# Gated cross-attention followed by a routed mixture-of-experts feed-forward block

A Trainium2 kernel in raw Bass, and a series of changes to it. Each change is traced through the code, then its result is given.

The kernel pipelines 16 batches through units k from -2 to 15, each of 12 steps. A unit computes softmax and value products for batch k, row maxima and V for batch k + 1, transposed context, K and Q for batch k + 2, and the attention output of batch k - 1. PE writes three rotating PSUM banks in `ring`, the double-buffered transposed scores in `st`, and the value sums in `pv`. ACT does the exponentials and most PSUM copies, DVE the maxima and low-order halves, Pool `p_lo`, the placing of `onehot`, and `blocks`, and SP the DMAs. Explicit semaphore counts order the engines, with `ring_free` guarding each `ring` bank by the semaphore of its previous user, and the expert feed-forward follows the units.

## The inputs

The reference program's inputs, by name, type and shape:

~~~text
x: float32 [16, 56, 128]
ctx_1024: float32 [16, 1500, 128]
mask_BxSxS2_if1: int32 [16, 56, 1500]
g_xattn: float32 [1]
g_ffn: float32 [1]
L0_xattn_qw: float32 [128, 128]
L0_xattn_qb: float32 [128]
L0_xattn_kw: float32 [128, 128]
L0_xattn_kb: float32 [128]
L0_xattn_vw: float32 [128, 128]
L0_xattn_vb: float32 [128]
L0_xattn_ow: float32 [128, 128]
L0_xattn_ob: float32 [128]
L0_ffn_gate_w: float32 [128, 8]
L0_ffn_bias: float32 [8]
L0_ffn_up_w: float32 [8, 128, 512]
L0_ffn_up_b: float32 [8, 512]
L0_ffn_down_w: float32 [8, 512, 128]
L0_ffn_down_b: float32 [8, 128]
L0_ffn_sw_up: float32 [128, 512]
L0_ffn_sb_up: float32 [512]
L0_ffn_sw_down: float32 [512, 128]
L0_ffn_sb_down: float32 [128]
~~~

## The kernel

This version passes the check below. Parts that the changes do not touch are left out, as marked.

~~~python
from contextlib import ExitStack
import numpy as np
import concourse.bass as bass
from concourse import mybir
ALU = mybir.AluOpType
ACT = mybir.ActivationFunctionType
F32 = mybir.dt.float32
F16 = mybir.dt.float16
I32 = mybir.dt.int32
AX = mybir.AxisListType
P = 128
B, S, D, H = 16, 56, 128, 16
DH = D // H
NK = 1500
KT = 12
KLAST = NK - (KT - 1) * P
PAIRS = H // 2
QW = 2 * S
HQ = H * S
RT = HQ // P
TOK = B * S
TT = TOK // P
MROW = 64
ONEROW = 96
QSPLIT = ONEROW - MROW
NR = S + 1
ROWS = MROW + NR
NCH = 3
CH = 512
VW = 2 * DH + 1
V_SCALE = 16.0
P_SCALE = 256.0
WIN = 4
H0 = [min(P * t // S, H - WIN) for t in range(RT)]
BIG = 32768.0
E = 8
NE = E + 1
HID = 4 * D
HC = HID // P
EPS = 1e-5
HALF = TOK // 2
def constants():
# ... lines 43 to 48 left out
    onehot = np.tile(skip.astype(np.float16) * np.float16(BIG), (1, 2 * PAIRS))
    rank = np.tile(np.arange(E, 0, -1, dtype=np.float32), (P, TT))
# ... lines 51 to 58 left out
def flamingo_kernel(nc, d, out):
    with ExitStack() as ctx:
        def sb(name, shape, dt=F32):
            return ctx.enter_context(nc.sbuf_tensor(name, shape, dt))
        def sem(name):
            return ctx.enter_context(nc.semaphore(name))
# ... lines 65 to 136 left out
        k_dram = nc.dram_tensor("k_dram", (2, P, NK), F16, kind="Internal").ap()
        ring = ctx.enter_context(nc.psum_tensor("ring", [P, 3, 512], F32))
        st = ctx.enter_context(nc.psum_tensor("st", [P, 2, 2, 512], F32))
        pv = ctx.enter_context(nc.psum_tensor("pv", [P, 512], F32))
# ... lines 141 to 143 left out
        w_turned w_copied stats_done rstd_var rstd_done ln_done ln_turned ln_copied q_made q_stored
        ctx_turned ctx_copied k_made k_hi_stored k_lo_stored v_made v_stored
        mask_abs_done any_done mask_ready onehot_placed q_blanked q_spread q_hi_done q_built blocks_zeroed v_hi_stored p_hi_done p_lo_done sums_read ones_placed
        q_moved scored max_read max_merged max_turned max_copied
        st_made exps_done pv_done recip_done normed_done blocks_done attn_made attn_stored dve_step
        ffn_consts gates_tanh projected x1_step x1_done ffn_var ffn_ln_done xn_turned xn_copied bias_turned
        bias_copied gate_made score_raw score_done route_step route_done route_turned route_copied
        bias_mixed acc_ready up_made hidden_done down_made mixed out_step out_ready out_stored
        """.split()
        s = {n: sem("s_" + n) for n in names}
        ctx_loaded = [sem(f"s_ctx_loaded{u}") for u in range(2)]
        mask_loaded = [sem(f"s_mask_loaded{u}") for u in range(2)]
        up_loaded = [sem(f"s_up_loaded{u}") for u in range(2)]
        down_loaded = [sem(f"s_down_loaded{u}") for u in range(2)]
        def turn(k, u):
            return k - u + 2
        keys_placed = [sem(f"s_keys_placed{c}") for c in range(NCH)]
        block = ctx.enter_context(nc.Block())
        mr = slice(MROW, ROWS)
        QA, QB = slice(MROW, ONEROW), slice(ONEROW + 1, ROWS)
        def known(k, below):
            return isinstance(k, int) and k < below
        def tile_keys(j):
            return P if j < KT - 1 else KLAST
        def chunk(c):
            return slice(c * CH, min((c + 1) * CH, NK))
        STEPS, done = [], 0
        for others, count in (("V0", 2), ("V1 T0", 1), ("V2 T1", 1), ("K0 T2", 2), ("K1", 2), ("K2", 2),
                              ("A0", 3), ("Q0 Q1", 2), ("", 3), ("", 3), ("", 3), ("M0 M1 -", 0)):
            scores = [("S", done + i) for i in range(count)]
            others = [None if x == "-" else (x[0], int(x[1])) for x in others.split()]
            STEPS.append(scores[:1] + others + scores[1:])
            done += count
        Q_STEP = STEPS.index(next(step for step in STEPS if ("Q", 0) in step))
        ORDER = [slot for step in STEPS for slot in step]
        assert done == PAIRS * NCH and len(ORDER) % 3 == 0
        RING = {slot: i % 3 for i, slot in enumerate(ORDER) if slot}
        KIND = {"V": (1, NCH, "v_stored"), "T": (2, NCH, "ctx_copied"), "K": (2, NCH, "k_lo_stored"),
                "Q": (2, 2, "q_built"), "A": (-1, 1, "attn_stored"), "S": (1, PAIRS * NCH, "max_read"),
                "M": (1, 2, "max_copied")}
        def present(slot, k):
            off = KIND[slot[0]][0]
            return not isinstance(k, int) or 0 <= k + off < B
        def ring_free(pe, k, slot):
            i = ORDER.index(slot)
            while True:
                i -= 3
                if i < 0:
                    i, k = i + len(ORDER), k - 1
                if known(k, -2):
                    return
                if ORDER[i] and present(ORDER[i], k):
                    off, count, name = KIND[ORDER[i][0]]
                    pe.wait_ge(s[name], count * (k + off) + ORDER[i][1] + 1)
                    return
        def sp_load_batch(sp, n):
            k, u = n
            src = d["ctx"][bass.ds(k, 1), :, :]
            sp.dma_start(ctx_raw[:, u, 0:KT - 1, :],
                         src[:, 0:(KT - 1) * P, :].rearrange("b (t p) d -> p (b t) d", p=P)).then_inc(ctx_loaded[u], 16)
            sp.dma_start(ctx_raw[0:KLAST, u, KT - 1, :],
                         src[:, (KT - 1) * P:NK, :].rearrange("b p d -> p (b d)")).then_inc(ctx_loaded[u], 16)
            msk = d["mask"][bass.ds(k, 1), :, :].rearrange("b q k -> q (b k)")
            sp.dma_start(mask_raw[QA, u, :], msk[0:QSPLIT, :]).then_inc(mask_loaded[u], 16)
            sp.dma_start(mask_raw[QB, u, :], msk[QSPLIT:S, :]).then_inc(mask_loaded[u], 16)
        def sp_place(sp, n, c):
            k, u = n
            if not known(k, 2):
                sp.wait_ge(s["st_made"], KT * (k - 2) + 4 * (c + 1))
            for rows in (QA, QB):
                nq = rows.stop - rows.start
                sp.dma_start(keys[rows, u, :, chunk(c)],
                             mask_add[rows, chunk(c)].unsqueeze(1).to_broadcast([nq, PAIRS, chunk(c).stop - c * CH]))\
                    .then_inc(keys_placed[c], 16)
            if c == 0:
                sp.wait_ge(s["k_spilled"], 32 * (k + 1))
            for r in range(4):
                sp.dma_start(keys[16 * r:16 * r + 16, u, :, chunk(c)],
                             k_dram[r % 2, :, chunk(c)].rearrange("(p i) k -> i p k", i=16))\
                    .then_inc(keys_placed[c], 16)
        def sp_unit(sp, b):
            k, u = b
            n = (k + 2, u)
            if not known(k, -2) and not (isinstance(k, int) and k + 2 >= B):
                sp.wait_ge(s["k_lo_stored"], NCH * (k + 3))
                sp.dma_start(k_dram[0], k_hi[:, :]).then_inc(s["k_spilled"], 16)
                sp.dma_start(k_dram[1], k_lo[:, :]).then_inc(s["k_spilled"], 16)
                if not (isinstance(k, int) and (k + 3 >= B or k + 3 < 2)):
                    sp_load_batch(sp, (k + 3, 1 - u))
                for c in range(NCH):
                    sp_place(sp, n, c)
        def pe_ctx_turn(pe, b, c):
            k, u = b
            ring_free(pe, k, ("T", c))
            if c == 0:
                pe.wait_ge(ctx_loaded[u], 16 * turn(k + 2, u))
            for i in range(4):
                j = 4 * c + i
                m = tile_keys(j)
                mm = nc.tensor.transpose(ring[:, RING[("T", c)], i * P:i * P + m],
                                         ctx_raw[0:m, u, j, :], ident[0:m, 0:m])
            mm.then_inc(s["ctx_turned"], 1)
        def pe_k(pe, b, c):
            k, u = b
            ring_free(pe, k, ("K", c))
            pe.wait_ge(s["ctx_copied"], NCH * (k + 2) + c + 1)
            w = chunk(c).stop - c * CH
            nc.tensor.matmul(ring[:, RING[("K", c)], 0:w], w_t[:, 1, :], ctxT[:, chunk(c)],
                             start=True, stop=True).then_inc(s["k_made"], 1)
        def pe_v(pe, b, c):
            k, u = b
            ring_free(pe, k, ("V", c))
            for i in range(4):
                j = 4 * c + i
                m = tile_keys(j)
                mm = nc.tensor.matmul(ring[0:m, RING[("V", c)], i * P:(i + 1) * P], ctxT[:, j * P:j * P + m],
                                      w_t[:, 2, :], start=True, stop=True)
            mm.then_inc(s["v_made"], 1)
        def pe_q_waits(pe, b):
            for g in range(2):
                ring_free(pe, b[0], ("Q", g))
            pe.wait_ge(s["q_blanked"], 2 * (b[0] + 3))
        def pe_q(pe, b, g):
            bank = ring[0:64, RING[("Q", g)], 0:4 * QW].rearrange("r (p h q) -> r p h q", p=4, h=2)
            for i in range(4):
                for h in range(2):
                    mm = nc.tensor.matmul(bank[:, i, h, :], q_any[mr, 4 * g + i, h, :, :].rearrange("q r d -> q (r d)"),
                                          skip[mr, :], start=True, stop=True)
            mm.then_inc(s["q_spread"], 1)
        def pe_score(pe, b, m):
            k, u = b
            c, p = divmod(m, PAIRS)
            w = chunk(c).stop - c * CH
            ring_free(pe, k, ("S", m))
            if m == 0:
                pe.wait_ge(s["q_moved"], k + 2)
            if p == 0:
                pe.wait_ge(keys_placed[c], 96 * (k + 2))
            nc.tensor.matmul(ring[0:QW, RING[("S", m)], 0:w],
                             qrs[0:ROWS, 1 - u, p, :, :].rearrange("r h q -> r (h q)"),
                             keys[0:ROWS, 1 - u, p, chunk(c)], start=True, stop=True).then_inc(s["scored"], 1)
        def pe_max_row(pe, b, g):
            k, u = b
            ring_free(pe, k, ("M", g))
            if g == 0:
                pe.wait_ge(s["max_merged"], k + 2)
            for i in range(4):
                mm = nc.tensor.matmul(ring[ONEROW:ONEROW + 1, RING[("M", g)], i * QW:(i + 1) * QW],
                                      neg_max[:, 4 * g + i:4 * g + i + 1], ident[0:QW, 0:QW], start=True, stop=True)
            mm.then_inc(s["max_turned"], 1)
        def pe_scores_t(pe, b, j):
            k, u = b
            m = tile_keys(j)
            if j == 0:
                pe.wait_ge(s["max_copied"], 2 * (k + 1))
            if j >= 2 or not known(k, 1):
                pe.wait_ge(s["p_hi_done"], KT * k + j - 1)
            for p in range(PAIRS):
                mm = nc.tensor.matmul(st[0:m, j % 2, p // 4, QW * (p % 4):QW * (p % 4 + 1)],
                                      keys[0:ROWS, u, p, j * P:j * P + m],
                                      qrs[0:ROWS, u, p, :, :].rearrange("r h q -> r (h q)"),
                                      start=True, stop=True)
            mm.then_inc(s["st_made"], 1)
        def pe_pv(pe, b, j):
            k, u = b
            m = tile_keys(j)
            pe.wait_ge(s["p_lo_done"], KT * k + j + 1)
            if j == 0:
                pe.wait_ge(s["v_stored"], NCH * (k + 1))
                if not known(k, 1):
                    pe.wait_ge(s["sums_read"], k)
            for t in range(RT):
                for part in (p_hi, p_lo):
                    mm = nc.tensor.matmul(pv_win[:, t, :, :].rearrange("p h w -> p (h w)"),
                                          part[0:m, j % 3, t * P:(t + 1) * P],
                                          v_ext[0:m, u, j, H0[t]:H0[t] + WIN, :].rearrange("p h w -> p (h w)"),
                                          start=(j == 0 and t == 0 and part is p_hi),
                                          stop=(j == KT - 1 and part is p_lo), skip_group_check=True)
            mm.then_inc(s["pv_done"], 1)
        def pe_attn(pe, b):
            k, u = b
            if known(-k if isinstance(k, int) else k, -B + 1):
                pe.wait_ge(s["attn_stored"], B - 1)
            else:
                ring_free(pe, k, ("A", 0))
            pe.wait_ge(s["blocks_done"], k)
            for t in range(RT):
                mm = nc.tensor.matmul(ring[:, RING[("A", 0)], 0:S], blocks[:, t, :], pick[:, t, :],
                                      start=(t == 0), stop=(t == RT - 1))
            mm.then_inc(s["attn_made"], 1)
        PE_SLOT = {"T": pe_ctx_turn, "K": pe_k, "V": pe_v, "S": pe_score, "M": pe_max_row,
                   "Q": pe_q, "A": lambda pe, b, c: pe_attn(pe, b)}
        def attends(k):
            return not isinstance(k, int) or k >= 0
        LAG = 2
        def pe_unit(pe, b):
            k, u = b
            for j in range(KT):
                if attends(k):
                    pe_scores_t(pe, b, j)
                if j == Q_STEP and present(("Q", 0), k):
                    pe_q_waits(pe, b)
                for slot in STEPS[j]:
                    if slot and slot[0] != "M" and present(slot, k):
                        PE_SLOT[slot[0]](pe, b, slot[1])
                if j >= LAG and attends(k):
                    pe_pv(pe, b, j - LAG)
                if j < LAG and attends(k - 1) and not known(k, 1):
                    pe_pv(pe, (k - 1, 1 - u), KT - LAG + j)
            for g in range(2):
                if present(("M", g), k):
                    pe_max_row(pe, b, g)
        def act_ctx(act, b, c):
            k, u = b
            act.wait_ge(s["ctx_turned"], NCH * (k + 2) + c + 1)
            if not known(k, -1):
                act.wait_ge(s["v_made"], NCH * (k + 1) + c + 1)
            w = chunk(c).stop - c * CH
            nc.scalar.activation(ctxT[:, chunk(c)], ring[:, RING[("T", c)], 0:w],
                                 ACT.Copy).then_inc(s["ctx_copied"], 1)
        def act_k_hi(act, b, c):
            k, u = b
            act.wait_ge(s["k_made"], NCH * (k + 2) + c + 1)
            if c == 0 and not known(k, -1):
                for x in keys_placed:
                    act.wait_ge(x, 96 * (k + 2))
            w = chunk(c).stop - c * CH
            nc.scalar.activation(k_hi[:, chunk(c)], ring[:, RING[("K", c)], 0:w], ACT.Identity,
                                 bias=k_bias[:, 0:1]).then_inc(s["k_hi_stored"], 1)
        def v_parts(b, c):
            v = 1 - b[1]
            src = ring[:, RING[("V", c)], :].rearrange("p (n w) -> p n w", w=DH)
            full = 4 if c < NCH - 1 else 3
            dst = v_ext[:, v, 4 * c:4 * c + full, :, :].rearrange("p i h w -> p (i h) w")
            out_ = [(src[:, 0:full * H, :], dst)]
            if c == NCH - 1:
                out_.append((src[0:KLAST, 3 * H:4 * H, :], v_ext[0:KLAST, v, KT - 1, :, :]))
            return out_
        def act_v(act, b, c):
            k, u = b
            act.wait_ge(s["v_made"], NCH * (k + 1) + c + 1)
            if not known(k, 1):
                act.wait_ge(s["pv_done"], KT * (k - 1) + 4 * (c + 1))
            for src, dst in v_parts(b, c):
                op = nc.scalar.activation(dst[:, :, 0:DH], src, ACT.Copy, scale=V_SCALE)
            op.then_inc(s["v_hi_stored"], 1)
        def act_query(act, b):
            k, u = b
            act.wait_ge(s["any_done"], 2 * (k + 3))
            if not known(k, -1):
                act.wait_ge(s["q_spread"], 2 * (k + 2))
            for h in range(2):
                nc.scalar.activation(q_any[mr, :, h, :, h * DH:(h + 1) * DH],
                                     q_all[mr, bass.ds(k + 2, 1), :].rearrange("q b (p d) -> q (b p) d", p=PAIRS)
                                     [:, :, h * DH:(h + 1) * DH].unsqueeze(2).to_broadcast([NR, PAIRS, 4, DH]),
                                     ACT.Copy, scale=any_key[mr, 0:1]).then_inc(s["q_blanked"], 1)
        def act_q_hi(act, b, g):
            k, u = b
            act.wait_ge(s["q_spread"], 2 * (k + 2) + g + 1)
            if not known(k, -1):
                act.wait_ge(s["q_built"], 2 * (k + 1) + g + 1)
            nc.scalar.activation(q_hi[:, g, :], ring[0:64, RING[("Q", g)], 0:4 * QW], ACT.Copy,
                                 scale=lo_row[:, 0:1]).then_inc(s["q_hi_done"], 1)
        def act_attn(act, b):
            k, u = b
            act.wait_ge(s["attn_made"], k)
            nc.scalar.activation(attnT[:, bass.ds((k - 1) * S, S)], ring[:, RING[("A", 0)], 0:S], ACT.Identity,
                                 bias=v_bias[:, 0:1]).then_inc(s["attn_stored"], 1)
        def act_max_row(act, b, g):
            k, u = b
            act.wait_ge(s["max_turned"], 2 * (k + 1) + g + 1)
            nc.scalar.activation(qrs[ONEROW:ONEROW + 1, 1 - u, 4 * g:4 * g + 4, :, :].rearrange("r p h q -> r (p h q)"),
                                 ring[ONEROW:ONEROW + 1, RING[("M", g)], 0:4 * QW],
                                 ACT.Copy).then_inc(s["max_copied"], 1)
        def act_exp(act, b, j):
            k, u = b
            m = tile_keys(j)
            act.wait_ge(s["st_made"], KT * k + j + 1)
            if j >= 3 or not known(k, 1):
                act.wait_ge(s["pv_done"], KT * k + j - 2)
            nc.scalar.activation(probs[0:m, j % 3, :].rearrange("p (h c) -> p h c", h=2),
                                 st[0:m, j % 2, :, 0:HQ // 2], ACT.Exp, bias=p_scale[0:m, 0:1])\
                .then_inc(s["exps_done"], 1)
        def act_exp_hi(act, b, j):
            m = tile_keys(j)
            nc.scalar.activation(p_hi[0:m, j % 3, :].rearrange("p (h c) -> p h c", h=2),
                                 st[0:m, j % 2, :, 0:HQ // 2], ACT.Exp, bias=p_scale[0:m, 0:1])\
                .then_inc(s["p_hi_done"], 1)
        ACT_SLOT = {"T": act_ctx, "K": act_k_hi, "V": act_v,
                    "Q": act_q_hi, "A": lambda act, b, c: act_attn(act, b)}
        def act_unit(act, b):
            k, u = b
            for j in range(KT):
                if j == Q_STEP - 1 and present(("Q", 0), k):
                    act_query(act, b)
                if attends(k):
                    act_exp(act, b, j)
                for slot in STEPS[j]:
                    if slot and slot[0] in ACT_SLOT and present(slot, k):
                        ACT_SLOT[slot[0]](act, b, slot[1])
                if attends(k):
                    act_exp_hi(act, b, j)
            for g in range(2):
                if present(("M", g), k):
                    act_max_row(act, b, g)
        def dve_mask(dve, b):
            k, u = b
            dve.wait_ge(mask_loaded[u], 16 * turn(k + 2, u))
            nc.vector.tensor_reduce(mask_abs[mr, :], mask_raw[mr, u, :], AX.X, ALU.max,
                                    apply_absolute_value=True).then_inc(s["mask_abs_done"], 1)
            dve.wait_ge(s["mask_abs_done"], k + 3)
            if not known(k, -1):
                dve.wait_ge(s["q_blanked"], 2 * (k + 2))
                dve.wait_ge(s["onehot_placed"], k + 2)
            nc.vector.tensor_scalar(any_key[mr, :], mask_abs[mr, :], 0.0, None,
                                    ALU.is_gt).then_inc(s["any_done"], 1)
            dve.wait_ge(s["any_done"], 2 * (k + 2) + 1)
            nc.vector.tensor_scalar(fill[mr, :], any_key[mr, :], -BIG, None, ALU.mult).then_inc(s["any_done"], 1)
            dve.wait_ge(s["any_done"], 2 * (k + 2) + 2)
            if not known(k, -1):
                for x in keys_placed:
                    dve.wait_ge(x, 96 * (k + 2))
            nc.vector.tensor_scalar(mask_add[mr, :], mask_raw[mr, u, :], 0.0, fill[mr, 0:1],
                                    ALU.is_equal, ALU.mult).then_inc(s["mask_ready"], 1)
        def dve_k_lo(dve, b, c):
            k, u = b
            dve.wait_ge(s["k_hi_stored"], NCH * (k + 2) + c + 1)
            w = chunk(c).stop - c * CH
            nc.vector.scalar_tensor_tensor(out=k_lo[:, chunk(c)], in0=ring[:, RING[("K", c)], 0:w],
                                           scalar=k_bias[:, 0:1], in1=k_hi[:, chunk(c)],
                                           op0=ALU.add, op1=ALU.subtract).then_inc(s["k_lo_stored"], 1)
        def dve_v_lo(dve, b, c):
            k, u = b
            dve.wait_ge(s["v_hi_stored"], NCH * (k + 1) + c + 1)
            for src, dst in v_parts(b, c):
                op = nc.vector.scalar_tensor_tensor(out=dst[:, :, DH:2 * DH], in0=src, scalar=V_SCALE,
                                                    in1=dst[:, :, 0:DH], op0=ALU.mult, op1=ALU.subtract)
            op.then_inc(s["v_stored"], 1)
        def dve_q(dve, b, g):
            k, u = b
            dve.wait_ge(s["q_hi_done"], 2 * (k + 2) + g + 1)
            if g == 0 and not known(k, -1):
                dve.wait_ge(s["q_moved"], k + 2)
            nc.vector.tensor_tensor(q_stage[0:64, 4 * g:4 * g + 4, :, :].rearrange("r p h q -> r (p h q)"),
                                    ring[0:64, RING[("Q", g)], 0:4 * QW], q_hi[:, g, :],
                                    ALU.subtract).then_inc(s["q_built"], 1)
        def dve_move_q(dve, b):
            k, u = b
            dve.wait_ge(s["q_built"], 2 * (k + 2))
            dve.wait_ge(s["onehot_placed"], k + 2)
            if not known(k, 1):
                dve.wait_ge(s["st_made"], KT * k)
            nc.vector.tensor_copy(qrs[0:ROWS, 1 - u, :, :, :].rearrange("r p h q -> r (p h q)"),
                                  q_stage[0:ROWS, :, :, :].rearrange("r p h q -> r (p h q)"))\
                .then_inc(s["q_moved"], 1)
        def dve_max(dve, b, m):
            k, u = b
            c, p = divmod(m, PAIRS)
            w = chunk(c).stop - c * CH
            dve.wait_ge(s["scored"], PAIRS * NCH * (k + 1) + m + 1)
            nc.vector.tensor_reduce(max_part[:, p, c:c + 1], ring[0:QW, RING[("S", m)], 0:w], AX.X,
                                    ALU.max).then_inc(s["max_read"], 1)
        def dve_merge_max(dve, b):
            k, u = b
            dve.wait_ge(s["max_read"], PAIRS * NCH * (k + 2))
            if not known(k, 0):
                dve.wait_ge(s["max_turned"], 2 * (k + 1))
            nc.vector.tensor_reduce(neg_max[:, :], max_part[:, :, :], AX.X, ALU.max,
                                    negate=True).then_inc(s["max_merged"], 1)
        def dve_norm(dve, b):
            k, u = b
            dve.wait_ge(s["pv_done"], KT * k)
            nc.vector.reciprocal(recip[:, :], pv_win[:, :, WIN - 1, VW - 1:VW]).then_inc(s["recip_done"], 1)
            nc.vector.tensor_reduce(pv_sum[:, :, :].rearrange("p n w -> p (n w)"),
                                    pv_win[:, :, :, 0:2 * DH].rearrange("p t h (v w) -> p (t h) w v", v=2),
                                    AX.X, ALU.add).then_inc(s["sums_read"], 1)
            dve.wait_ge(s["recip_done"], k)
            dve.wait_ge(s["sums_read"], k)
            if not known(k, 2):
                dve.wait_ge(s["blocks_done"], k - 1)
            nc.vector.tensor_tensor(normed[:, :, :].rearrange("p t (h w) -> p t h w", h=WIN),
                                    pv_sum[:, :, :].rearrange("p (t h) w -> p t h w", t=RT),
                                    recip[:, :].unsqueeze(2).unsqueeze(3).to_broadcast([P, RT, WIN, DH]),
                                    ALU.mult).then_inc(s["normed_done"], 1)
        DVE_SLOT = {"K": dve_k_lo, "S": dve_max, "V": dve_v_lo, "Q": dve_q}
        def dve_unit(dve, b):
            k, u = b
            if present(("V", 0), k):
                dve_move_q(dve, b)
            for j in range(KT):
                if j == 2 and present(("A", 0), k):
                    dve_norm(dve, b)
                if j == 3 and present(("K", 0), k):
                    dve_mask(dve, b)
                for slot in STEPS[j]:
                    if slot and slot[0] in DVE_SLOT and present(slot, k):
                        DVE_SLOT[slot[0]](dve, b, slot[1])
            if present(("S", 0), k):
                dve_merge_max(dve, b)
        def pool_blocks(pool, b):
            k, u = b
            pool.wait_ge(s["normed_done"], k)
            if not known(k, 2):
                pool.wait_ge(s["attn_made"], k - 1)
            for t in range(RT):
                op = nc.gpsimd.tensor_tensor(blocks[:, t, DH * H0[t]:DH * (H0[t] + WIN)], normed[:, t, :],
                                             own[:, t, :], ALU.mult)
            op.then_inc(s["blocks_done"], 1)
        def pool_onehot(pool, b):
            k, u = b
            pool.wait_ge(s["any_done"], 2 * (k + 3))
            if not known(k, -1):
                pool.wait_ge(s["q_moved"], k + 2)
            if attends(k):
                pool.wait_ge(s["p_lo_done"], KT * k + Q_STEP)
            nc.gpsimd.tensor_tensor(q_stage[mr, :, :, :].rearrange("r p h q -> r (p h q)"), onehot[mr, :],
                                    any_key[mr, 0:1].to_broadcast([NR, PAIRS * QW]),
                                    ALU.mult).then_inc(s["onehot_placed"], 1)
        def pool_p_lo(pool, b, j):
            k, u = b
            m = tile_keys(j)
            if j == Q_STEP and present(("Q", 0), k):
                pool.wait_ge(s["onehot_placed"], k + 3)
            pool.wait_ge(s["p_hi_done"], KT * k + j + 1)
            nc.gpsimd.tensor_tensor(p_lo[0:m, j % 3, :], probs[0:m, j % 3, :], p_hi[0:m, j % 3, :],
                                    ALU.subtract).then_inc(s["p_lo_done"], 1)
        def pool_unit(pool, b):
            k, u = b
            for j in range(KT):
                if j == Q_STEP and present(("Q", 0), k):
                    pool_onehot(pool, b)
                if attends(k):
                    pool_p_lo(pool, b, j)
                if j == 3 and present(("A", 0), k):
                    pool_blocks(pool, b)
        def units(eng, unit):
            for k in (-2, -1, 0):
                unit(eng, (k, k % 2))
            with eng.Fori(1, B - 4, 2) as i:
                for v in range(2):
                    unit(eng, (eng.snap(i + v), 1 - v))
            for k in (B - 3, B - 2, B - 1):
                unit(eng, (k, k % 2))
        down_banks = [[ring[:, 0, :], ring[:, 1, :]], [ring[:, 2, :], pv[:, :]]]
        TILES = [range(0, 4), range(4, TT)]
        def sp_expert(sp, e, v):
            if e >= 2:
                sp.wait_ge(s["up_made"], HC * (e - 1))
            sp.dma_start(up_w[:, v, :], d["up_w"][bass.ds(e, 1), :, :].rearrange("e k i -> k (e i)"))\
                .then_inc(up_loaded[v], 16)
            if e >= 2:
                sp.wait_ge(s["down_made"], 2 * (e - 1))
            sp.dma_start(down_w[:, v, :, :],
                         d["down_w"][bass.ds(e, 1), :, :].rearrange("e (c i) h -> i (e c) h", c=HC))\
                .then_inc(down_loaded[v], 16)
        def pe_up(pe, e, v):
            pe.wait_ge(up_loaded[v], 8 * turn(e, v))
            for c in range(HC):
                if not isinstance(e, int) or 4 * e + c >= 2:
                    pe.wait_ge(s["hidden_done"], HC * e + c - 1)
                for h in range(2):
                    mm = nc.tensor.matmul(st[:, c % 2, h, 0:HALF], up_w[:, v, c * P:(c + 1) * P],
                                          xnT[:, h * HALF:(h + 1) * HALF], start=True, stop=True)
                mm.then_inc(s["up_made"], 1)
        def act_gelu(act, e, v):
            for c in range(HC):
                act.wait_ge(s["up_made"], HC * e + c + 1)
                if c == 0 and (not isinstance(e, int) or e >= 2):
                    act.wait_ge(s["down_made"], 2 * (e - 1))
                nc.scalar.activation(hidden[:, v, c, :].rearrange("p (h t) -> p h t", h=2),
                                     st[:, c % 2, :, 0:HALF], ACT.Gelu,
                                     bias=up_bias[:, bass.ds(e * HC + c, 1)]).then_inc(s["hidden_done"], 1)
        def pe_down(pe, e, v):
            pe.wait_ge(down_loaded[v], 8 * turn(e, v))
            pe.wait_ge(s["hidden_done"], HC * (e + 1))
            for h in range(2):
                if not isinstance(e, int) or e >= 2:
                    pe.wait_ge(s["mixed"], 2 * (e - 2) + h + 1)
                for i, t in enumerate(TILES[h]):
                    for c in range(HC):
                        mm = nc.tensor.matmul(down_banks[v][h][:, i * P:(i + 1) * P],
                                              hidden[:, v, c, t * P:(t + 1) * P], down_w[:, v, c, :],
                                              start=(c == 0), stop=(c == HC - 1))
                mm.then_inc(s["down_made"], 1)
        def dve_mix(dve, e, v):
            for h in range(2):
                dve.wait_ge(s["down_made"], 2 * e + h + 1)
                if not isinstance(e, int) or e >= 1:
                    dve.wait_ge(s["mixed"], 2 * (e - 1) + h + 1)
                for i, t in enumerate(TILES[h]):
                    op = nc.vector.scalar_tensor_tensor(out=acc[:, t, :], in0=down_banks[v][h][:, i * P:(i + 1) * P],
                                                        scalar=route[:, bass.ds(e, 1), t:t + 1]
                                                        .rearrange("p e t -> p (e t)"),
                                                        in1=acc[:, t, :], op0=ALU.mult, op1=ALU.add)
                op.then_inc(s["mixed"], 1)
        @block.sync
        def _(sp):
# ... lines 641 to 646 left out
            sp.dma_start(q_bias[mr, :], d["qb"].unsqueeze(0).to_broadcast([NR, D])).then_inc(s["consts_loaded"], 16)
            sp.dma_start(k_bias[:, :], d["kb"].unsqueeze(1)).then_inc(s["consts_loaded"], 16)
            sp.dma_start(v_bias[:, :], d["vb"].unsqueeze(1)).then_inc(s["consts_loaded"], 16)
            sp.dma_start(onehot[mr, :], d["c_onehot"]).then_inc(s["consts_loaded"], 16)
# ... lines 651 to 678 left out
        NFFN = 9
        NCONST = 6
        @block.scalar
        def _(act):
# ... lines 683 to 687 left out
            act.wait_ge(s["ln_turned"], 1)
            nc.scalar.activation(lnT[:, 0:8 * NR], ring[:, 1, 0:8 * NR], ACT.Copy).then_inc(s["ln_copied"], 1)
            act.wait_ge(s["ln_turned"], 2)
            nc.scalar.activation(lnT[:, 8 * NR:16 * NR], ring[:, 2, 0:8 * NR], ACT.Copy).then_inc(s["ln_copied"], 1)
            act.wait_ge(s["consts_loaded"], 16 * NCONST)
            act.wait_ge(s["ones_set"], 4)
# ... lines 694 to 705 left out
            act.wait_ge(s["bias_turned"], 1)
            nc.scalar.activation(up_bias[:, :], ring[:, 0, 0:NE * HC], ACT.Copy).then_inc(s["bias_copied"], 1)
            act.wait_ge(s["score_raw"], 1)
            nc.scalar.activation(score[:, :, :], score[:, :, :], ACT.Sigmoid).then_inc(s["score_done"], 1)
# ... lines 710 to 794 left out
        def _(dve):
            nc.vector.memset(xq[ONEROW:ONEROW + 1, :, :], 0.0).then_inc(s["dve_step"], 1)
            nc.vector.memset(p_scale[:, :], float(np.log(P_SCALE))).then_inc(s["ones_set"], 1)
            nc.vector.memset(lo_row[0:32, :], 0.0).then_inc(s["ones_set"], 1)
            nc.vector.memset(lo_row[32:64, :], 1.0).then_inc(s["ones_set"], 1)
# ... lines 800 to 806 left out
            for b in range(B):
                dve.wait_ge(s["stats_done"], B if b == 0 else B + b)
                nc.vector.bn_aggr(mv[mr, b, :], stat[mr, b, :]).then_inc(s["stats_done"], 1)
            dve.wait_ge(s["stats_done"], 2 * B)
            nc.vector.tensor_scalar(rstd[mr, :], mv[mr, :, 1:2].rearrange("p b o -> p (b o)"), EPS, None,
                                    ALU.add).then_inc(s["stats_done"], 1)
            dve.wait_ge(s["rstd_var"], 1)
            nc.vector.reciprocal(rstd[mr, :], rstd[mr, :]).then_inc(s["rstd_done"], 1)
# ... lines 815 to 831 left out
            for h in range(2):
                t0, t1 = TILES[h][0], TILES[h][-1] + 1
                dve.wait_ge(s["projected"], h + 1)
                nc.vector.tensor_tensor(xn[:, t0:t1, :],
                                        down_banks[0][h][:, 0:(t1 - t0) * P].rearrange("p (t d) -> p t d", d=D),
                                        o_bias[:, :].unsqueeze(1).to_broadcast([P, t1 - t0, D]),
                                        ALU.add).then_inc(s["x1_step"], 1)
            for h in range(2):
                t0, t1 = TILES[h][0], TILES[h][-1] + 1
                dve.wait_ge(s["x1_step"], h + 1)
                nc.vector.scalar_tensor_tensor(out=x_tok[:, t0:t1, :], in0=xn[:, t0:t1, :], scalar=tanh_g[:, 0:1],
                                               in1=x_tok[:, t0:t1, :], op0=ALU.mult,
                                               op1=ALU.add).then_inc(s["x1_done"], 1)
            for t in range(TT):
                if t in (0, 4):
# ... lines 847 to 852 left out
            nc.vector.tensor_scalar(ln_rstd[:, :], ln_mv[:, :, 1:2].rearrange("p t o -> p (t o)"), EPS, None,
                                    ALU.add).then_inc(s["ffn_var"], 1)
            dve.wait_ge(s["ffn_ln_done"], 1)
            nc.vector.reciprocal(ln_rstd[:, :], ln_rstd[:, :]).then_inc(s["ffn_var"], 1)
# ... lines 857 to 861 left out
            nc.vector.tensor_tensor(score[:, :, :], ring[:, 1, 0:TT * E].rearrange("p (t e) -> p t e", e=E),
                                    gate_b[:, :].unsqueeze(1).to_broadcast([P, TT, E]),
                                    ALU.add).then_inc(s["score_raw"], 1)
            dve.wait_ge(s["score_done"], 1)
            steps = [0]
            def then(op):
                op.then_inc(s["route_step"], 1)
                steps[0] += 1
                dve.wait_ge(s["route_step"], steps[0])
            def over_experts(v):
                return v.unsqueeze(2).to_broadcast([P, TT, E])
# ... lines 873 to 889 left out
            nc.vector.tensor_tensor(route[:, 0:E, :].rearrange("p e t -> p t e"), pick1[:, :, :], pick2[:, :, :],
                                    ALU.add).then_inc(s["route_done"], 1)
            for h in range(2):
                t0, t1 = TILES[h][0], TILES[h][-1] + 1
# ... lines 894 to 907 left out
            dve.wait_ge(s["out_step"], 1)
            nc.vector.tensor_scalar(tmpv[:, :], tmpv[:, :], 0.1, 1e-6, ALU.mult, ALU.add).then_inc(s["out_step"], 1)
            dve.wait_ge(s["out_step"], 2)
            nc.vector.reciprocal(tmpv[:, :], tmpv[:, :]).then_inc(s["out_step"], 1)
# ... lines 912 to 921 left out
        def _(pool):
            nc.gpsimd.memset(mask_raw[ONEROW:ONEROW + 1, :, :], 1).then_inc(s["blocks_zeroed"], 1)
            pool.wait_ge(s["blocks_zeroed"], 1)
            nc.gpsimd.memset(q_any[mr, :, :, :, :], 0.0).then_inc(s["blocks_zeroed"], 1)
            pool.wait_ge(s["blocks_zeroed"], 2)
            nc.gpsimd.memset(blocks[:, :, :], 0.0).then_inc(s["blocks_zeroed"], 1)
            pool.wait_ge(s["blocks_zeroed"], 3)
            pool.wait_ge(s["consts_loaded"], 16 * NCONST)
            pool.wait_ge(s["q_stored"], 1)
            units(pool, pool_unit)
            pool_blocks(pool, (B, 0))
_INS = {
# ... lines 934 to 938 left out
def kernel(**inputs):
# ... lines 940 to 949 left out
    for k, a in arrays.items():
        feeds["in_" + k] = a
        aps[k] = nc.dram_tensor("in_" + k, a.shape, mybir.dt.from_np(a.dtype), kind="ExternalInput").ap()
    out = nc.dram_tensor("out_0", (B, S, D), F32, kind="ExternalOutput").ap()
# ... lines 954 to 957 left out
~~~

## The check

Each version is built for the chip and then run in the instruction-level simulator with its race detector on. The run must end, and the outputs must be finite and agree with the reference within bounds. A version can fail by a data race (a PSUM bank conflict among them), a semaphore race, a deadlock, NaN or inf, wrong values, a read of memory that it has not written, or a refusal by the build. The simulator fills memory that was never written with NaN and refuses most reads of bytes that still belong to an earlier tile.

## Change 1, to the kernel above

~~~diff
--- before.py
+++ after.py
@@ -356,8 +356,8 @@
         def act_ctx(act, b, c):
             k, u = b
             act.wait_ge(s["ctx_turned"], NCH * (k + 2) + c + 1)
-            if not known(k, -1):
-                act.wait_ge(s["v_made"], NCH * (k + 1) + c + 1)
+            if c == 0 and not known(k, -1):
+                act.wait_ge(s["v_made"], NCH * (k + 2))
             w = chunk(c).stop - c * CH
             nc.scalar.activation(ctxT[:, chunk(c)], ring[:, RING[("T", c)], 0:w],
                                  ACT.Copy).then_inc(s["ctx_copied"], 1)
~~~

The change makes `act_ctx` wait once, at chunk 0, for all three of the unit's `v_made` increments instead of for one per chunk. Two things are to be checked: whether PE can reach and issue V2 without needing anything ACT issues after its wait at T0, and whether `v_made` reaches `NCH * (k + 2)` in every unit where that wait is made.

ACT runs V1 and then T0 in step 1, so its wait at T0 covers V2, which PE issues in step 2. Before T0, ACT has issued `act_exp_hi` for tile 0 and `act_v` for V1. On PE, the `pe_pv` calls of steps 0 and 1 use tiles 10 and 11 of the unit before, whose exponentials are already issued. `pe_scores_t` for tile 2 waits for `p_hi_done` at `KT * k + 1`, which is tile 0. S3 needs `max_read` of S2. `ring_free` for V2 looks three slots back to V1 and waits for `v_stored` at `NCH * (k + 1) + 2`, which needs `act_v` and `dve_v_lo` for V1 only. PE therefore issues V2 while ACT stands at T0.

V is present in units -1 to 14 and adds 3 per unit, so unit k brings `v_made` to `NCH * (k + 2)`, which is 3 in unit -1. T is present in units -2 to 13, and unit -2 skips the wait through `known(k, -1)`. The one count is at least each chunk's former count, so `ctxT` is still read before it is overwritten.

Verdict: it passes the check.

Result: the version passed the check.

## Change 2, on top of change 1

This one passes the check and is taken as given; a later change starts from it.

~~~diff
--- before.py
+++ after.py
@@ -167,14 +167,16 @@
             return P if j < KT - 1 else KLAST
         def chunk(c):
             return slice(c * CH, min((c + 1) * CH, NK))
+        S_PER_STEP = [1, 2, 2, 2, 2, 2, 3, 3, 3, 2, 2, 0]
         STEPS, done = [], 0
-        for others, count in (("V0", 2), ("V1 T0", 1), ("V2 T1", 1), ("K0 T2", 2), ("K1", 2), ("K2", 2),
-                              ("A0", 3), ("Q0 Q1", 2), ("", 3), ("", 3), ("", 3), ("M0 M1 -", 0)):
-            scores = [("S", done + i) for i in range(count)]
-            others = [None if x == "-" else (x[0], int(x[1])) for x in others.split()]
-            STEPS.append(scores[:1] + others + scores[1:])
+        for j, count in enumerate(S_PER_STEP):
+            STEPS.append({2: [("V", 0), ("V", 1), ("V", 2)], 3: [("T", 0), ("T", 1), ("T", 2)],
+                          4: [("K", 0), ("K", 1), ("K", 2)], 5: [("A", 0)],
+                          KT - 1: [("M", 0), ("M", 1), None]}.get(j, [])
+                         + [("S", done + i) for i in range(count)])
             done += count
-        Q_STEP = STEPS.index(next(step for step in STEPS if ("Q", 0) in step))
+        Q_STEP = 7
+        STEPS[Q_STEP][1:1] = [("Q", 0), ("Q", 1)]
         ORDER = [slot for step in STEPS for slot in step]
         assert done == PAIRS * NCH and len(ORDER) % 3 == 0
         RING = {slot: i % 3 for i, slot in enumerate(ORDER) if slot}
@@ -339,13 +341,13 @@
         def pe_unit(pe, b):
             k, u = b
             for j in range(KT):
-                if attends(k):
-                    pe_scores_t(pe, b, j)
                 if j == Q_STEP and present(("Q", 0), k):
                     pe_q_waits(pe, b)
                 for slot in STEPS[j]:
                     if slot and slot[0] != "M" and present(slot, k):
                         PE_SLOT[slot[0]](pe, b, slot[1])
+                if attends(k):
+                    pe_scores_t(pe, b, j)
                 if j >= LAG and attends(k):
                     pe_pv(pe, b, j - LAG)
                 if j < LAG and attends(k - 1) and not known(k, 1):
@@ -382,8 +384,8 @@
         def act_v(act, b, c):
             k, u = b
             act.wait_ge(s["v_made"], NCH * (k + 1) + c + 1)
-            if not known(k, 1):
-                act.wait_ge(s["pv_done"], KT * (k - 1) + 4 * (c + 1))
+            if c == 0 and not known(k, 1):
+                act.wait_ge(s["pv_done"], KT * k)
             for src, dst in v_parts(b, c):
                 op = nc.scalar.activation(dst[:, :, 0:DH], src, ACT.Copy, scale=V_SCALE)
             op.then_inc(s["v_hi_stored"], 1)
@@ -421,14 +423,10 @@
             act.wait_ge(s["st_made"], KT * k + j + 1)
             if j >= 3 or not known(k, 1):
                 act.wait_ge(s["pv_done"], KT * k + j - 2)
-            nc.scalar.activation(probs[0:m, j % 3, :].rearrange("p (h c) -> p h c", h=2),
-                                 st[0:m, j % 2, :, 0:HQ // 2], ACT.Exp, bias=p_scale[0:m, 0:1])\
-                .then_inc(s["exps_done"], 1)
-        def act_exp_hi(act, b, j):
-            m = tile_keys(j)
-            nc.scalar.activation(p_hi[0:m, j % 3, :].rearrange("p (h c) -> p h c", h=2),
-                                 st[0:m, j % 2, :, 0:HQ // 2], ACT.Exp, bias=p_scale[0:m, 0:1])\
-                .then_inc(s["p_hi_done"], 1)
+            for dst, what in ((probs, "exps_done"), (p_hi, "p_hi_done")):
+                nc.scalar.activation(dst[0:m, j % 3, :].rearrange("p (h c) -> p h c", h=2),
+                                     st[0:m, j % 2, :, 0:HQ // 2], ACT.Exp, bias=p_scale[0:m, 0:1])\
+                    .then_inc(s[what], 1)
         ACT_SLOT = {"T": act_ctx, "K": act_k_hi, "V": act_v,
                     "Q": act_q_hi, "A": lambda act, b, c: act_attn(act, b)}
         def act_unit(act, b):
@@ -436,13 +434,11 @@
             for j in range(KT):
                 if j == Q_STEP - 1 and present(("Q", 0), k):
                     act_query(act, b)
-                if attends(k):
-                    act_exp(act, b, j)
                 for slot in STEPS[j]:
                     if slot and slot[0] in ACT_SLOT and present(slot, k):
                         ACT_SLOT[slot[0]](act, b, slot[1])
                 if attends(k):
-                    act_exp_hi(act, b, j)
+                    act_exp(act, b, j)
             for g in range(2):
                 if present(("M", g), k):
                     act_max_row(act, b, g)
~~~

## Change 3, to the kernel above

~~~diff
--- before.py
+++ after.py
@@ -346,6 +346,8 @@
                 for slot in STEPS[j]:
                     if slot and slot[0] != "M" and present(slot, k):
                         PE_SLOT[slot[0]](pe, b, slot[1])
+                if attends(k):
+                    pe_scores_t(pe, b, j)
                 if j >= LAG and attends(k):
                     pe_pv(pe, b, j - LAG)
                 if j < LAG and attends(k - 1) and not known(k, 1):
~~~

The change adds a call of `pe_scores_t` in `pe_unit` after the ring slots of each step, leaving the call at the step's start in place. Two things are to be checked: whether `st_made` rises by exactly `KT` per unit, as its waiters count, and whether every write of an `st` buffer is ordered against the reads in `act_exp` and `act_exp_hi`.

`pe_scores_t` ends with `mm.then_inc(s["st_made"], 1)` and is now called twice in each of the 12 steps, so `st_made` rises by 24 per unit. Its waiters count 12. `act_exp` for tile 1 of unit 0 waits for 2, which the second call for tile 0 already supplies.

In unit 0, step 0, the first call writes `st[0:m, 0]` and brings `st_made` to 1, which is all that `act_exp` for tile 0 waits for. PE then issues S0, V0 and S1. Their waits are on `q_moved`, `keys_placed`, `max_copied` and `max_read`, none of which follows that `act_exp`. The second call waits only for `max_copied` at 2, already met, because `known(k, 1)` drops the `p_hi_done` wait for j below 2. Its matmuls rewrite both banks of `st[0:m, 0]` while ACT may be reading them, and no semaphore orders the two. The Trainium skill ("PSUM — Partial Sum Buffer") calls a TensorE write beside a ScalarE read in one bank and quadrant a collision, in which colliding reads return wrong data. This is met at tile 0, before the miscount matters at tile 1.

Verdict: it fails with a data race.

Result: the version failed with a data race.

~~~text
PsumBankConflict: PSUM bank conflict (core 0): Activation READ(st) and the earlier PE WRITE(st) both use PSUM bank 3, partitions 0-31, and nothing orders them: the earlier instruction is PE instruction #160 and engine Activation is only synchronized with PE instructions through #150. Two engines may not access one 2048-byte PSUM bank within the same 32-partition quadrant at the same time, reads included and whether or not their bytes overlap (here partitions 0-127 on PE and 0-127 on Activation): the bank is one single-ported RAM per partition and the hardware does not arbitrate. On trn2 the NEFF runs to completion and NRT reports TRAINIUM_NC_ERROR_TYPE_PSUM_COLLISION (NRT_EXEC_COMPLETED_WITH_ERR, code 1004), a colliding read can return corrupted data and a colliding Activation or DVE write is mostly dropped; measured for every pairing of a PE write, an Activation read or write and a DVE read or write in one block, clean across quadrants and across banks. Order the two with a semaphore wait, or put them on different banks. (neuron-cc's scheduler fences such pairs, in a pass concourse does not run; Tile serializes the accesses to each PSUM bank.)
[cut]
~~~

## Change 4, on top of change 2

~~~diff
--- before.py
+++ after.py
@@ -461,10 +461,16 @@
                     dve.wait_ge(x, 96 * (k + 2))
             nc.vector.tensor_scalar(mask_add[mr, :], mask_raw[mr, u, :], 0.0, fill[mr, 0:1],
                                     ALU.is_equal, ALU.mult).then_inc(s["mask_ready"], 1)
-        def dve_k_lo(dve, b, c):
-            k, u = b
+        def dve_k(dve, b, c):
+            k, u = b
+            dve.wait_ge(s["k_made"], NCH * (k + 2) + c + 1)
+            if c == 0 and not known(k, -1):
+                for x in keys_placed:
+                    dve.wait_ge(x, 96 * (k + 2))
+            w = chunk(c).stop - c * CH
+            nc.vector.tensor_scalar(k_hi[:, chunk(c)], ring[:, RING[("K", c)], 0:w], k_bias[:, 0:1], None,
+                                    ALU.add).then_inc(s["k_hi_stored"], 1)
             dve.wait_ge(s["k_hi_stored"], NCH * (k + 2) + c + 1)
-            w = chunk(c).stop - c * CH
             nc.vector.scalar_tensor_tensor(out=k_lo[:, chunk(c)], in0=ring[:, RING[("K", c)], 0:w],
                                            scalar=k_bias[:, 0:1], in1=k_hi[:, chunk(c)],
                                            op0=ALU.add, op1=ALU.subtract).then_inc(s["k_lo_stored"], 1)
@@ -521,7 +527,7 @@
                                     pv_sum[:, :, :].rearrange("p (t h) w -> p t h w", t=RT),
                                     recip[:, :].unsqueeze(2).unsqueeze(3).to_broadcast([P, RT, WIN, DH]),
                                     ALU.mult).then_inc(s["normed_done"], 1)
-        DVE_SLOT = {"K": dve_k_lo, "S": dve_max, "V": dve_v_lo, "Q": dve_q}
+        DVE_SLOT = {"K": dve_k, "S": dve_max, "V": dve_v_lo, "Q": dve_q}
         def dve_unit(dve, b):
             k, u = b
             if present(("V", 0), k):
~~~

The change replaces `dve_k_lo` with `dve_k`, which computes `k_hi` from the `ring` bank on DVE before `k_lo`, and points `DVE_SLOT` at it. Two things are to be checked: whether each chunk of `k_hi` has one writer and one `k_hi_stored` increment across `ACT_SLOT` and `DVE_SLOT`, and whether the `keys_placed` waits keep `k_hi` intact until SP has spilled it.

`DVE_SLOT` now maps K to `dve_k`, which writes `k_hi[:, chunk(c)]` and increments `k_hi_stored`. `ACT_SLOT` still maps K to `act_k_hi`, which does the same from the same bank. Each chunk thus has two writers and two increments, 6 per unit where the waits count 3.

In unit -2, K0 has index 13 in `ORDER`, so it lies in bank 1. `act_k_hi` and `dve_k` both wait for `k_made` at 1 and then read `ring[:, 1, 0:512]` on all 128 partitions. Neither waits for the other: the `k_hi_stored` wait in `dve_k` comes after its first read. The Trainium skill ("PSUM — Partial Sum Buffer") counts a ScalarE read beside a VectorE read in one bank and quadrant as a collision. The reads come first, ahead of the doubled count, which would let `k_lo` be formed while a write of `k_hi` is in flight.

The `keys_placed` waits are sound. Each batch adds 6 DMAs of 16, so 96 per chunk. A count of `96 * (k + 2)` covers batch k + 1, whose key DMAs follow the `k_spilled` wait. They do not order ACT against DVE, so the collision stands.

Verdict: it fails with a data race.

Result: the version failed with a data race.

~~~text
PsumBankConflict: PSUM bank conflict (core 0): DVE READ(ring) and the earlier Activation READ(ring) both use PSUM bank 1, partitions 0-31, and nothing orders them: the earlier instruction is Activation instruction #8 and engine DVE is only synchronized with Activation instructions through #7. Two engines may not access one 2048-byte PSUM bank within the same 32-partition quadrant at the same time, reads included and whether or not their bytes overlap (here partitions 0-127 on Activation and 0-127 on DVE): the bank is one single-ported RAM per partition and the hardware does not arbitrate. On trn2 the NEFF runs to completion and NRT reports TRAINIUM_NC_ERROR_TYPE_PSUM_COLLISION (NRT_EXEC_COMPLETED_WITH_ERR, code 1004), a colliding read can return corrupted data and a colliding Activation or DVE write is mostly dropped; measured for every pairing of a PE write, an Activation read or write and a DVE read or write in one block, clean across quadrants and across banks. Order the two with a semaphore wait, or put them on different banks. (neuron-cc's scheduler fences such pairs, in a pass concourse does not run; Tile serializes the accesses to each PSUM bank.)
[cut]
~~~
